# Third layer moved out of the tail into the next phase's products, with its PSUM output placed beside the picked rows; first-phase weight splits and second-tile transposes rescheduled

A Trainium2 kernel in raw Bass, reviewed for correctness before it was run.

## The reference

~~~python
import numpy as np
import jax
import jax.numpy as jnp
def _softmax(x, axis=-1):
    return jax.nn.softmax(x, axis=axis)
def _gelu(x):
    return jax.nn.gelu(x, approximate=True)
def _silu(x):
    return jax.nn.silu(x)
def _sigmoid(x):
    return jax.nn.sigmoid(x)
def _layernorm(x, axis=-1, eps=1e-05):
    m = jnp.mean(x, axis=axis, keepdims=True)
    v = jnp.var(x, axis=axis, keepdims=True)
    return (x - m) / jnp.sqrt(v + eps)
def _scatter_add(tgt, idx, src, axis=0):
    return tgt.at[idx].add(src)
def _segment_sum(src, seg, n):
    return jax.ops.segment_sum(src, seg, n)
kernel_name = 'mk_dlrm_tower_d1_rec_r8_b48892'
def setup_inputs(seed: int=0):
    np.random.seed(seed)
    _w = jnp.asarray
    def _rec_inputs():
        import jax
        import jax.numpy as jnp
        _tk = jax.random.key(seed)
        ids = jnp.stack([jax.random.randint(jax.random.fold_in(_tk, 200 + f), (2048,), 0, v, jnp.int32) for f, v in enumerate([1000, 1000, 12500, 1250, 12500, 1250, 125000, 1000, 1000, 1250, 1000, 1250, 1000, 1000, 1000, 1250, 1000, 1000, 12500, 12500, 1000, 12500, 1000, 12500, 1250, 12500])], axis=1)
        tbl_0 = 0.05 * jax.random.normal(jax.random.fold_in(_tk, 500 + 0), (1000, 128), jnp.float32)
        tbl_1 = 0.05 * jax.random.normal(jax.random.fold_in(_tk, 500 + 1), (1000, 128), jnp.float32)
        tbl_2 = 0.05 * jax.random.normal(jax.random.fold_in(_tk, 500 + 2), (12500, 128), jnp.float32)
        tbl_3 = 0.05 * jax.random.normal(jax.random.fold_in(_tk, 500 + 3), (1250, 128), jnp.float32)
        tbl_4 = 0.05 * jax.random.normal(jax.random.fold_in(_tk, 500 + 4), (12500, 128), jnp.float32)
        tbl_5 = 0.05 * jax.random.normal(jax.random.fold_in(_tk, 500 + 5), (1250, 128), jnp.float32)
        tbl_6 = 0.05 * jax.random.normal(jax.random.fold_in(_tk, 500 + 6), (125000, 128), jnp.float32)
        tbl_7 = 0.05 * jax.random.normal(jax.random.fold_in(_tk, 500 + 7), (1000, 128), jnp.float32)
        tbl_8 = 0.05 * jax.random.normal(jax.random.fold_in(_tk, 500 + 8), (1000, 128), jnp.float32)
        tbl_9 = 0.05 * jax.random.normal(jax.random.fold_in(_tk, 500 + 9), (1250, 128), jnp.float32)
        tbl_10 = 0.05 * jax.random.normal(jax.random.fold_in(_tk, 500 + 10), (1000, 128), jnp.float32)
        tbl_11 = 0.05 * jax.random.normal(jax.random.fold_in(_tk, 500 + 11), (1250, 128), jnp.float32)
        tbl_12 = 0.05 * jax.random.normal(jax.random.fold_in(_tk, 500 + 12), (1000, 128), jnp.float32)
        tbl_13 = 0.05 * jax.random.normal(jax.random.fold_in(_tk, 500 + 13), (1000, 128), jnp.float32)
        tbl_14 = 0.05 * jax.random.normal(jax.random.fold_in(_tk, 500 + 14), (1000, 128), jnp.float32)
        tbl_15 = 0.05 * jax.random.normal(jax.random.fold_in(_tk, 500 + 15), (1250, 128), jnp.float32)
        tbl_16 = 0.05 * jax.random.normal(jax.random.fold_in(_tk, 500 + 16), (1000, 128), jnp.float32)
        tbl_17 = 0.05 * jax.random.normal(jax.random.fold_in(_tk, 500 + 17), (1000, 128), jnp.float32)
        tbl_18 = 0.05 * jax.random.normal(jax.random.fold_in(_tk, 500 + 18), (12500, 128), jnp.float32)
        tbl_19 = 0.05 * jax.random.normal(jax.random.fold_in(_tk, 500 + 19), (12500, 128), jnp.float32)
        tbl_20 = 0.05 * jax.random.normal(jax.random.fold_in(_tk, 500 + 20), (1000, 128), jnp.float32)
        tbl_21 = 0.05 * jax.random.normal(jax.random.fold_in(_tk, 500 + 21), (12500, 128), jnp.float32)
        tbl_22 = 0.05 * jax.random.normal(jax.random.fold_in(_tk, 500 + 22), (1000, 128), jnp.float32)
        tbl_23 = 0.05 * jax.random.normal(jax.random.fold_in(_tk, 500 + 23), (12500, 128), jnp.float32)
        tbl_24 = 0.05 * jax.random.normal(jax.random.fold_in(_tk, 500 + 24), (1250, 128), jnp.float32)
        tbl_25 = 0.05 * jax.random.normal(jax.random.fold_in(_tk, 500 + 25), (12500, 128), jnp.float32)
        _rk = jax.random.fold_in(_tk, 7)
        r_dense_features = -0.000292821 + 1.00034 * jax.random.normal(jax.random.fold_in(_rk, 101), (2048, 128), jnp.float32)
        W_top1 = 0.0405887 * jax.random.normal(jax.random.fold_in(_tk, 801), (607, 512), jnp.float32)
        W_top2 = 0.0441942 * jax.random.normal(jax.random.fold_in(_tk, 802), (512, 256), jnp.float32)
        W_top3 = 0.0625 * jax.random.normal(jax.random.fold_in(_tk, 803), (256, 1), jnp.float32)
        b_top1 = jnp.zeros((512,), jnp.float32)
        b_top2 = jnp.zeros((256,), jnp.float32)
        return (r_dense_features, ids, tbl_0, tbl_1, tbl_2, tbl_3, tbl_4, tbl_5, tbl_6, tbl_7, tbl_8, tbl_9, tbl_10, tbl_11, tbl_12, tbl_13, tbl_14, tbl_15, tbl_16, tbl_17, tbl_18, tbl_19, tbl_20, tbl_21, tbl_22, tbl_23, tbl_24, tbl_25, W_top1, b_top1, W_top2, b_top2, W_top3)
    r_dense_features, ids, tbl_0, tbl_1, tbl_2, tbl_3, tbl_4, tbl_5, tbl_6, tbl_7, tbl_8, tbl_9, tbl_10, tbl_11, tbl_12, tbl_13, tbl_14, tbl_15, tbl_16, tbl_17, tbl_18, tbl_19, tbl_20, tbl_21, tbl_22, tbl_23, tbl_24, tbl_25, W_top1, b_top1, W_top2, b_top2, W_top3 = _rec_inputs()
    def _L0_rec_setup():
        import jax, jax.numpy as jnp
        import numpy as np
        F = 26
        _TRIU_I, _TRIU_J = np.triu_indices(F + 1, k=1)
        key = jax.random.key(seed)
        k1, k2 = jax.random.split(key)
        B, D = (4096, 128)
        dense_features = jax.random.normal(k1, (B, D), dtype=jnp.float32)
        sparse_features = jax.random.normal(k2, (B, F, D), dtype=jnp.float32)
        return {'dense_features': dense_features, 'sparse_features': sparse_features}
    _L0_rec_all = _L0_rec_setup()
    _L0_rec_in = {k: v for k, v in _L0_rec_all.items() if k in ()}
    del _L0_rec_all
    return {'r_dense_features': r_dense_features, 'ids': ids, 'tbl_0': tbl_0, 'tbl_1': tbl_1, 'tbl_2': tbl_2, 'tbl_3': tbl_3, 'tbl_4': tbl_4, 'tbl_5': tbl_5, 'tbl_6': tbl_6, 'tbl_7': tbl_7, 'tbl_8': tbl_8, 'tbl_9': tbl_9, 'tbl_10': tbl_10, 'tbl_11': tbl_11, 'tbl_12': tbl_12, 'tbl_13': tbl_13, 'tbl_14': tbl_14, 'tbl_15': tbl_15, 'tbl_16': tbl_16, 'tbl_17': tbl_17, 'tbl_18': tbl_18, 'tbl_19': tbl_19, 'tbl_20': tbl_20, 'tbl_21': tbl_21, 'tbl_22': tbl_22, 'tbl_23': tbl_23, 'tbl_24': tbl_24, 'tbl_25': tbl_25, 'W_top1': W_top1, 'b_top1': b_top1, 'W_top2': W_top2, 'b_top2': b_top2, 'W_top3': W_top3}
def reference(r_dense_features, ids, tbl_0, tbl_1, tbl_2, tbl_3, tbl_4, tbl_5, tbl_6, tbl_7, tbl_8, tbl_9, tbl_10, tbl_11, tbl_12, tbl_13, tbl_14, tbl_15, tbl_16, tbl_17, tbl_18, tbl_19, tbl_20, tbl_21, tbl_22, tbl_23, tbl_24, tbl_25, W_top1, b_top1, W_top2, b_top2, W_top3):
    import jax
    import jax.numpy as jnp
    def _L0_rec_ref(dense_features, sparse_features):
        import jax, jax.numpy as jnp
        import numpy as np
        F = 26
        _TRIU_I, _TRIU_J = np.triu_indices(F + 1, k=1)
        combined = jnp.concatenate([dense_features[:, None, :], sparse_features], axis=1)
        interactions = jnp.einsum('bfd,bgd->bfg', combined, combined)
        interactions_flat = interactions[:, _TRIU_I, _TRIU_J]
        return jnp.concatenate([dense_features, interactions_flat], axis=1)
    e = jnp.stack([tbl_0[ids[:, 0]], tbl_1[ids[:, 1]], tbl_2[ids[:, 2]], tbl_3[ids[:, 3]], tbl_4[ids[:, 4]], tbl_5[ids[:, 5]], tbl_6[ids[:, 6]], tbl_7[ids[:, 7]], tbl_8[ids[:, 8]], tbl_9[ids[:, 9]], tbl_10[ids[:, 10]], tbl_11[ids[:, 11]], tbl_12[ids[:, 12]], tbl_13[ids[:, 13]], tbl_14[ids[:, 14]], tbl_15[ids[:, 15]], tbl_16[ids[:, 16]], tbl_17[ids[:, 17]], tbl_18[ids[:, 18]], tbl_19[ids[:, 19]], tbl_20[ids[:, 20]], tbl_21[ids[:, 21]], tbl_22[ids[:, 22]], tbl_23[ids[:, 23]], tbl_24[ids[:, 24]], tbl_25[ids[:, 25]]], axis=1)
    z = _L0_rec_ref(r_dense_features, e)
    z = z.reshape(z.shape[0], -1)
    h = jnp.concatenate([z, r_dense_features], axis=1)
    h = jnp.maximum(h @ W_top1 + b_top1, 0.0)
    h = jnp.maximum(h @ W_top2 + b_top2, 0.0)
    y = h @ W_top3
    return y
_drawn_inputs = setup_inputs
def setup_inputs(seed=0):
    import zlib
    import numpy as np
    out = dict(_drawn_inputs(seed))
    spreads = {'b_top1': (0.0, 0.1), 'b_top2': (0.0, 0.1)}
    factors = {}
    for name, (base, spread) in spreads.items():
        noise = np.random.default_rng([zlib.crc32(name.encode()), seed]).standard_normal(out[name].shape)
        drawn = base * np.exp(spread * noise) if base else spread * noise
        out[name] = jnp.asarray(drawn.astype(out[name].dtype))
    for name, factor in factors.items():
        out[name] = (out[name] * factor).astype(out[name].dtype)
    return out
~~~

## The kernel before

This version passed the check below.

~~~python
from contextlib import ExitStack
import concourse.bass as bass
from concourse import mybir
F32 = mybir.dt.float32
F16 = mybir.dt.float16
F32R = mybir.dt.float32r
I32 = mybir.dt.int32
ALU = mybir.AluOpType
ACT = mybir.ActivationFunctionType
P = 128
BATCH, D = 2048, 128
VOCAB = [1000, 1000, 12500, 1250, 12500, 1250, 125000, 1000, 1000, 1250, 1000, 1250, 1000,
         1000, 1000, 1250, 1000, 1000, 12500, 12500, 1000, 12500, 1000, 12500, 1250, 12500]
H1, H2 = 512, 256
SLOTS = len(VOCAB) + 1
COLS = SLOTS - 1
PAIRS = SLOTS * COLS // 2
PAIR_START = [c * COLS - c * (c - 1) // 2 for c in range(COLS)]
PICKED = [12, 13, 14, 16, 17, 22]
NX = len(PICKED)
ROWS = 1000
VP, VQ = 125, ROWS // 125
assert all(VOCAB[f] == ROWS for f in PICKED)
HI, LO = 0, 1
BATCHES = [(0, 1, 4), (4, 1, 4), (8, 1, 4), (12, 4, 2), (19, 1, 4), (24, 1, 3)]
NB = len(BATCHES)
HB = NB // 2
assert NB % 2 == 0
ARRIVING = [s + k * step for s, step, count in BATCHES for k in range(count)]
PLACE = [sum(x[2] for x in BATCHES[:b]) for b in range(NB)]
NG = len(ARRIVING) - 1
assert sorted(ARRIVING + [f + 1 for f in PICKED]) == list(range(SLOTS))
TILES = BATCH // P
TP = 2
PHASES = TILES // TP
NS = TP * P
RING = 4
ROUNDS = TILES // RING
assert RING == 2 * TP
GT = P // 4
GROUPS = TP * GT
PITCH = 32
KZ = PAIRS // 3
M1, M2 = H1 // P, H2 // P
PIECES = NX + 4
U_Z, U_ZT, U_H1, U_H2, U_Y = 0, 4, 6, 8, 9
USES = 10
V, S = 0, 1
EMPTIER = [S, V, S, V, V, V, S, S, S, V]
CHUNKS = [range(0, 4), range(0), range(4, 6), range(6, 7), range(7, 8), range(8, 9), range(9, 10)]
assert len(CHUNKS) == NX + 1
FIRST_TILE = [range(0), range(0), range(0), range(0, 2), range(2, 4), range(4, 6)]
SECOND_TILE = [range(0, 2), range(2, 4), range(4, 5), range(5, 6), range(0)]
assert len(FIRST_TILE) == NX
def even(batches):
    return [b for b in batches if b % 2 == 0]
def odd(batches):
    return [b for b in batches if b % 2 == 1]
def emptied(engine, uses):
    return sum(e == engine for e in EMPTIER[:uses])
def dlrm_tower(nc, dense, ids, tables, w1_in, b1_in, w2_in, b2_in, w3_in, out):
    with ExitStack() as ctx:
        def sb(name, shape, dt):
            return ctx.enter_context(nc.sbuf_tensor(name, shape, dt))
        def psum(name, shape):
            return ctx.enter_context(nc.psum_tensor(name, shape, F32))
        def sem(name):
            return ctx.enter_context(nc.semaphore(name))
        ident = sb("ident", [P, P], F32)
        ident16 = sb("ident16", [P, P], F16)
        vocab_i = sb("vocab_i", [P, VQ], I32)
        vocab_f = sb("vocab_f", [P, VQ], F32)
        ids_all = sb("ids_all", [P, TILES, len(VOCAB)], I32)
        ids16 = sb("ids16", [P, NX, TILES], F16)
        ids_phase = sb("ids_phase", [P, NX, TP], F16)
        ids_tile = sb("ids_tile", [P, RING, len(VOCAB)], I32)
        arrived = sb("arrived", [P, RING, NG + 1, D], F32)
        cols = sb("cols", [P, TP, P, PITCH], F32)
        pairs = sb("pairs", [GROUPS, 4, PAIRS], F32)
        ids_wide = sb("ids_wide", [P, 2, NS], F16)
        onehot = sb("onehot", [P, 2, VQ, NS], F32R)
        table = sb("table", [P, NX, 2, VQ * D], F32R)
        h1_full = sb("h1_full", [P, M1, NS], F32)
        h2 = sb("h2", [P, M2, NS], F32)
        w1 = sb("w1", [P, 2, 4, M1, P], F32R)
        w2 = sb("w2", [P, 2, M1, M2, P], F32R)
        with nc.sbuf_tensor("prod", [P, COLS, GROUPS], F32) as prod:
            pass
        h1 = sb("h1", [P, 2, M1, NS], F32R)
        with nc.sbuf_tensor("raw", [P, 2, VQ * D], F32) as raw:
            pass
        pairs_t = sb("pairs_t", [P, 2, 3, NS], F32R)
        dense_t = sb("dense_t", [P, 2, NS], F32R)
        w3 = sb("w3", [P, M2], F32)
        b1 = sb("b1", [P, M1], F32)
        b2 = sb("b2", [P, M2], F32)
        y_all = sb("y_all", [P, TILES], F32)
        ps_ids = psum("ps_ids", [P, NS])
        ps_pick = psum("ps_pick", [P, NS])
        ps_tr = psum("ps_tr", [P, 2, 4 * P])
        ps_prod = psum("ps_prod", [P, 4, 4, P])
        s_raw = [sem("s_raw0"), sem("s_raw1")]
        s_sum = sem("s_sum")
        s_hi = sem("s_hi")
        s_lo = sem("s_lo")
        s_ids = sem("s_ids")
        s_ids16 = sem("s_ids16")
        s_ident = sem("s_ident")
        s_ident0 = sem("s_ident0")
        s_const = sem("s_const")
        s_small = sem("s_small")
        s_zero = sem("s_zero")
        s_phase = sem("s_phase")
        s_idt = [sem(f"s_idt{k}") for k in range(RING)]
        s_dense = [sem(f"s_dense{k}") for k in range(RING)]
        s_rows = [sem(f"s_rows{k}") for k in range(RING)]
        s_wide_ps = sem("s_wide_ps")
        s_wide = sem("s_wide")
        s_onehot = sem("s_onehot")
        s_pick = sem("s_pick")
        s_picked = sem("s_picked")
        s_tr = sem("s_tr")
        s_cols = [sem("s_cols_v"), sem("s_cols_s")]
        s_prod_ps = sem("s_prod_ps")
        s_prod = [sem("s_prod_v"), sem("s_prod_s")]
        s_dense_hi = sem("s_dense_hi")
        s_dense_lo = sem("s_dense_lo")
        s_pairs_hi = sem("s_pairs_hi")
        s_h1_hi = sem("s_h1_hi")
        s_h1_lo = sem("s_h1_lo")
        s_tail_ps = sem("s_tail_ps")
        s_tail = [sem("s_tail_v"), sem("s_tail_s")]
        s_turn = sem("s_turn")
        s_turn_pe = sem("s_turn_pe")
        s_out = sem("s_out")
        ids_rows = ids.rearrange("(p t) f -> p t f", t=TILES)
        dense_rows = dense.rearrange("(p t) d -> p t d", t=TILES)
        def batch_columns(t, b):
            s0, step, count = BATCHES[b]
            return cols[:, t, :, s0:s0 + (count - 1) * step + 1:step].rearrange("d p s -> d s p")
        def empty_batch(engine, copy, me, n, t, b):
            count = BATCHES[b][2]
            engine.wait_ge(s_tr, (n * TP + t) * NB + b + 1)
            copy(batch_columns(t, b), ps_tr[:, b % 2, 0:count * P].rearrange("d (s p) -> d s p", s=count)
                 ).then_inc(s_cols[me], 1)
        def empty_products(copy, t, h, done):
            b = 2 * (h % 2)
            g = t * GT + 8 * h
            for j in range(4):
                at = slice(32 * j, 32 * j + 32)
                for_j = ps_prod[at, b:b + 2, :, j * COLS:(j + 1) * COLS].rearrange("r b g c -> r (b g) c")
                last = copy(prod[at, :, g:g + 8].rearrange("r c g -> r g c"), for_j)
            last.then_inc(done, 1)
        def empty_pairs(copy, u, done):
            for c in range(8 * u, min(8 * u + 8, COLS)):
                half = slice(GROUPS * (c % 2), GROUPS * (c % 2) + GROUPS)
                bank = ps_prod[half, u % 4, (c % 8) // 2].rearrange("g (j r) -> g j r", j=4)
                start, n = PAIR_START[c], COLS - c
                last = copy(pairs[:, :, start:start + n], bank[:, :, c + 1:SLOTS])
            last.then_inc(done, 1)
        def pair_rows(u):
            thirds = range(2) if u == U_ZT else range(2, 3)
            bank = ps_prod[0:KZ, u % 4].rearrange("k a b -> k (a b)")[:, 0:len(thirds) * NS]
            return thirds, bank.rearrange("k (z j g) -> k z j g", z=len(thirds), j=4)
        def pair_part(part, thirds):
            dst = pairs_t[0:KZ, part, thirds[0]:thirds[-1] + 1, :]
            return dst.rearrange("k z (g j) -> k z j g", j=4)
        def piece(i):
            buf = raw[:, i % 2, :]
            if i < NX:
                return buf[0:VP], table[0:VP, i, HI, :], table[0:VP, i, LO, :]
            if i < NX + 3:
                k0, count, rows = [(0, 1, P), (1, 2, KZ), (3, 1, KZ)][i - NX]
                src = buf[0:rows, 0:count * H1].rearrange("p (k j m) -> p k m j", k=count, m=M1)
                return src, w1[0:rows, HI, k0:k0 + count], w1[0:rows, LO, k0:k0 + count]
            src = buf.rearrange("p (k j m) -> p k m j", k=M1, m=M2)
            return src, w2[:, HI], w2[:, LO]
        block = ctx.enter_context(nc.Block())
        @block.sync
        def _(sp):
            sp.dma_start(ids_all[:], ids_rows).then_inc(s_ids, 16)
            def load_tile(r, k, first):
                if not first:
                    sp.wait_ge(s_rows[k], 16 * NG * r)
                sp.dma_start(ids_tile[:, k, :], ids_rows[:, bass.ds(r * RING + k, 1), :].rearrange("p a f -> p (a f)")
                             ).then_inc(s_idt[k], 16)
                if not first:
                    sp.wait_ge(s_tr, (r - 1) * RING * NB + (k + 1) * NB)
                sp.dma_start(arrived[:, k, 0, :], dense_rows[:, bass.ds(r * RING + k, 1), :].rearrange("p a d -> p (a d)")
                             ).then_inc(s_dense[k], 16)
            def load_piece(i):
                if i >= 2:
                    sp.wait_ge(s_lo, i - 1)
                buf = raw[:, i % 2, :]
                if i < NX:
                    sp.dma_start(buf[0:VP], tables[PICKED[i]].rearrange("(p q) d -> p (q d)", q=VQ)
                                 ).then_inc(s_raw[i % 2], 16)
                elif i == NX:
                    sp.dma_start(buf[:, 0:H1], w1_in[0:D, :]).then_inc(s_raw[i % 2], 16)
                    sp.dma_start(buf[:, H1:2 * H1], w1_in[D + PAIRS:, :]).then_inc(s_raw[i % 2], 16)
                elif i < NX + 3:
                    k0, count = [(0, 2), (2, 1)][i - NX - 1]
                    sp.dma_start(buf[0:KZ, 0:count * H1].rearrange("p (k h) -> p k h", k=count),
                                 w1_in[D + k0 * KZ:D + (k0 + count) * KZ, :].rearrange("(k p) h -> p k h", p=KZ)
                                 ).then_inc(s_raw[i % 2], 16)
                else:
                    sp.dma_start(buf, w2_in.rearrange("(p m) h -> p (m h)", m=M1)).then_inc(s_raw[i % 2], 16)
            load_tile(0, 0, True)
            load_piece(0)
            load_tile(0, 1, True)
            sp.dma_start(w3[:], w3_in.rearrange("(p m) o -> p (m o)", m=M2)).then_inc(s_small, 16)
            sp.dma_start(b1[:], b1_in.rearrange("(p m) -> p m", m=M1)).then_inc(s_small, 16)
            sp.dma_start(b2[:], b2_in.rearrange("(p m) -> p m", m=M2)).then_inc(s_small, 16)
            for i in range(1, PIECES):
                load_piece(i)
                if i < RING - 1:
                    load_tile(0, i + 1, True)
            with sp.Fori(1, ROUNDS) as r:
                for k in range(RING):
                    load_tile(r, k, False)
            sp.wait_ge(s_tail[V], PHASES * emptied(V, USES))
            sp.dma_start(out.rearrange("(p t) o -> p (t o)", t=TILES), y_all[:]).then_inc(s_out, 16)
            sp.wait_ge(s_out, 16)
        @block.gpsimd
        def _(pool):
            nc.gpsimd.memset(ident[:], 0.0).then_inc(s_ident0, 1)
            pool.wait_ge(s_ident0, 1)
            nc.gpsimd.affine_select(out=ident[:], in_=ident[:], compare_op=ALU.not_equal, fill=1.0, base=0,
                                    pattern=[[-1, P]], channel_multiplier=1).then_inc(s_ident, 1)
            nc.gpsimd.iota(vocab_i[:], pattern=[[1, VQ]], base=0, channel_multiplier=VQ).then_inc(s_ident, 1)
            def gather_tile(r, k, first):
                pool.wait_ge(s_idt[k], 16 * (r + 1))
                if not first:
                    pool.wait_ge(s_tr, (r - 1) * RING * NB + (k + 1) * NB)
                    pool.sem_inc(s_turn, 1)
                for a in range(1, NG + 1):
                    f = ARRIVING[a] - 1
                    pool.indirect_dma_start(arrived[:, k, a, :], None, tables[f],
                                            bass.IndirectOffsetOnAxis(ids_tile[:, k, f:f + 1], 0)
                                            ).then_inc(s_rows[k], 16)
            for k in range(RING):
                gather_tile(0, k, True)
            with pool.Fori(1, ROUNDS) as r:
                for k in range(RING):
                    gather_tile(r, k, False)
        @block.tensor
        def _(pe):
            def spread_ids(n, i):
                if i == 0:
                    pe.wait_ge(s_phase, n + 1)
                if not (isinstance(n, int) and n == 0 and i == 0):
                    pe.wait_ge(s_wide, n * NX + i)
                for t in range(TP):
                    last = nc.tensor.matmul(ps_ids[:, t * P:(t + 1) * P],
                                            ids_phase[:, i, t:t + 1].to_broadcast([P, P]), ident16[:],
                                            start=True, stop=True)
                last.then_inc(s_wide_ps, 1)
            def pick_rows(n, i, first):
                pe.wait_ge(s_onehot, (n * NX + i + 1) * VQ)
                if not (first and i == 0):
                    pe.wait_ge(s_picked, n * NX + i)
                if first:
                    pe.wait_ge(s_lo, i + 1)
                for q in range(VQ):
                    for part in (HI, LO):
                        last = nc.tensor.matmul(ps_pick[:], table[0:VP, i, part, q * D:(q + 1) * D],
                                                onehot[0:VP, i % 2, q, :],
                                                start=(q == 0 and part == 0), stop=(q == VQ - 1 and part == LO))
                last.then_inc(s_pick, 1)
            def transpose_batch(r, q, t, b):
                k = q * TP + t
                if b == 0:
                    pe.wait_ge(s_rows[k], 16 * NG * (r + 1))
                    pe.wait_ge(s_dense[k], 16 * (r + 1))
                if not (isinstance(r, int) and r == 0 and k == 0 and b < 2):
                    pe.wait_ge(s_cols[b % 2], (r * RING + k) * HB + b // 2)
                for s in range(BATCHES[b][2]):
                    last = nc.tensor.transpose(ps_tr[:, b % 2, s * P:(s + 1) * P],
                                               arrived[:, k, PLACE[b] + s, :], ident[:])
                last.then_inc(s_tr, 1)
            def multiply_tile(r, q, t, first):
                n = 2 * r + q
                for e in (V, S):
                    pe.wait_ge(s_cols[e], (n * TP + t + 1) * HB)
                if t == 0:
                    pe.wait_ge(s_picked, (n + 1) * NX)
                    if first:
                        pe.wait_ge(s_zero, 1)
                    else:
                        pe.wait_ge(s_tail[V], n * emptied(V, USES))
                        pe.wait_ge(s_tail[S], n * emptied(S, USES))
                for h in range(4):
                    if not (first and t == 0 and h < 2):
                        pe.wait_ge(s_prod[h % 2], (n * TP + t) * 2 + h // 2)
                    for g in range(8):
                        s = 4 * (8 * h + g)
                        dst = ps_prod[:, 2 * (h % 2) + g // 4, g % 4, 0:4 * COLS]
                        last = nc.tensor.matmul(dst, cols[:, t, s:s + 4, :].rearrange("d p s -> d (p s)"),
                                                cols[:, t, s:s + 4, 0:COLS], start=True, stop=True)
                    last.then_inc(s_prod_ps, 1)
                    if t == 0:
                        for b in SECOND_TILE[h + 1]:
                            transpose_batch(r, q, 1, b)
            def layer(dst, weights, inputs):
                parts = [(HI, HI), (HI, LO), (LO, HI)]
                for k, (w, x) in enumerate(zip(weights, inputs)):
                    for a, b in parts:
                        last = nc.tensor.matmul(dst, w[:, a], x[:, b], start=(k == 0 and (a, b) == parts[0]),
                                                stop=(k == len(inputs) - 1 and (a, b) == parts[-1]))
                return last
            def tail(n, chunk):
                base = [n * emptied(e, USES) for e in (V, S)]
                for u in CHUNKS[chunk]:
                    bank = ps_prod[:, u % 4].rearrange("p a b -> p (a b)")
                    if u >= 4:
                        e = EMPTIER[u - 4]
                        pe.wait_ge(s_tail[e], base[e] + emptied(e, u - 3))
                    if u == U_Z:
                        pe.wait_ge(s_prod[0], (n + 1) * TP * 2)
                        pe.wait_ge(s_prod[1], (n + 1) * TP * 2)
                    if u in (U_ZT, U_H1, U_Y):
                        pe.wait_ge(s_tail[V], base[V] + emptied(V, u))
                        pe.wait_ge(s_tail[S], base[S] + emptied(S, u))
                    if U_ZT <= u < U_H1:
                        pe.sem_inc(s_turn_pe, 1)
                    if u == U_H1:
                        pe.wait_ge(s_dense_lo, n + 1)
                    if u == U_H2:
                        pe.wait_ge(s_h1_lo, (n + 1) * M1)
                    if u < U_ZT:
                        for c in range(8 * u, min(8 * u + 8, COLS), 2):
                            last = nc.tensor.transpose(ps_prod[:, u % 4, (c % 8) // 2, :],
                                                       prod[:, c:c + 2, :].rearrange("r c g -> r (c g)"), ident[:])
                    elif u < U_H1:
                        thirds, dst = pair_rows(u)
                        for z, k in enumerate(thirds):
                            for j in range(4):
                                last = nc.tensor.transpose(dst[:, z, j, :], pairs[:, j, k * KZ:(k + 1) * KZ],
                                                           ident[0:GROUPS, 0:GROUPS])
                    elif u < U_H2:
                        for z in range(2):
                            m = 2 * (u - U_H1) + z
                            last = layer(bank[:, z * NS:(z + 1) * NS],
                                         [w1[:, :, 0, m, :]] + [w1[0:KZ, :, k + 1, m, :] for k in range(3)],
                                         [dense_t[:]] + [pairs_t[0:KZ, :, k, :] for k in range(3)])
                    elif u < U_Y:
                        for m in range(M2):
                            last = layer(bank[:, m * NS:(m + 1) * NS],
                                         [w2[:, :, k, m, :] for k in range(M1)], [h1[:, :, k, :] for k in range(M1)])
                    else:
                        for t in range(TP):
                            for k in range(M2):
                                last = nc.tensor.matmul(bank[:, t:t + 1], h2[:, k, t * P:(t + 1) * P],
                                                        w3[:, k:k + 1], start=(k == 0), stop=(k == M2 - 1))
                    last.then_inc(s_tail_ps, 1)
            def picks(r, q, first):
                n = 2 * r + q
                for i in range(NX):
                    if i + 2 < NX:
                        spread_ids(n, i + 2)
                    pick_rows(n, i, first)
                    if not first:
                        tail(n - 1, i)
                    for b in FIRST_TILE[i]:
                        transpose_batch(r, q, 0, b)
                for b in SECOND_TILE[0]:
                    transpose_batch(r, q, 1, b)
                if not first:
                    tail(n - 1, NX)
            def tiles(r, q, first, last):
                n = 2 * r + q
                for t in range(TP):
                    if not last:
                        spread_ids(n + 1, t)
                    multiply_tile(r, q, t, first)
            pe.wait_ge(s_const, 2)
            spread_ids(0, 0)
            spread_ids(0, 1)
            picks(0, 0, True)
            tiles(0, 0, True, False)
            pe.wait_ge(s_small, 16 * 3)
            pe.wait_ge(s_lo, PIECES)
            picks(0, 1, False)
            with pe.Fori(1, ROUNDS) as r:
                tiles(r - 1, 1, False, False)
                picks(r, 0, False)
                tiles(r, 0, False, False)
                picks(r, 1, False)
            tiles(ROUNDS - 1, 1, False, True)
            for chunk in range(len(CHUNKS)):
                tail(PHASES - 1, chunk)
        @block.vector
        def _(dve):
            copy = nc.vector.tensor_copy
            def one_hot(n, i, first):
                for q in range(VQ):
                    if q == 0:
                        dve.wait_ge(s_wide, n * NX + i + 1)
                        if not (first and i < 2):
                            dve.wait_ge(s_pick, n * NX + i - 1)
                    nc.vector.tensor_scalar(onehot[0:VP, i % 2, q, :], ids_wide[0:VP, i % 2, :],
                                            vocab_f[0:VP, q:q + 1], None, ALU.is_equal).then_inc(s_onehot, 1)
            def split_piece(i):
                src, hi, lo = piece(i)
                if i == NX:
                    dve.wait_ge(s_raw[i % 2], 16 * (i // 2 + 2))
                    nc.vector.tensor_tensor(raw[:, i % 2, 0:H1], raw[:, i % 2, 0:H1], raw[:, i % 2, H1:2 * H1],
                                            ALU.add).then_inc(s_sum, 1)
                dve.wait_ge(s_hi, i + 1)
                nc.vector.tensor_tensor(lo, src, hi.bitcast(F32), ALU.subtract).then_inc(s_lo, 1)
            def empty_tail(n, chunk):
                for u in CHUNKS[chunk]:
                    bank = ps_prod[:, u % 4].rearrange("p g c -> p (g c)")
                    if U_H1 <= u < U_H2:
                        for m in range(2 * (u - U_H1), 2 * (u - U_H1) + 2):
                            dve.wait_ge(s_h1_hi, n * M1 + m + 1)
                            nc.vector.tensor_tensor(h1[:, LO, m, :], h1_full[:, m, :], h1[:, HI, m, :].bitcast(F32),
                                                    ALU.subtract).then_inc(s_h1_lo, 1)
                    if EMPTIER[u] != V:
                        continue
                    dve.wait_ge(s_tail_ps, n * USES + u + 1)
                    if u < U_ZT:
                        empty_pairs(copy, u, s_tail[V])
                    elif u < U_H1:
                        thirds, src = pair_rows(u)
                        dve.wait_ge(s_pairs_hi, n * 2 + (u - U_ZT) + 1)
                        for z, k in enumerate(thirds):
                            last = nc.vector.tensor_tensor(pair_part(LO, [k])[:, 0], src[:, z],
                                                           pair_part(HI, [k])[:, 0].bitcast(F32), ALU.subtract)
                        last.then_inc(s_tail[V], 1)
                    else:
                        copy(y_all[:, bass.ds(n * TP, TP)], bank[:, 0:TP]).then_inc(s_tail[V], 1)
            def stage_ids(n):
                if not (isinstance(n, int) and n == 0):
                    dve.wait_ge(s_wide_ps, n * NX)
                copy(ids_phase[:], ids16[:, :, bass.ds(n * TP, TP)]).then_inc(s_phase, 1)
            def picks(n, first):
                for i in range(NX):
                    if first and 0 < i < NX - 1:
                        split_piece(i + 1)
                    if not first:
                        empty_tail(n - 1, i)
                    if i + 2 < NX:
                        one_hot(n, i + 2, first)
                    for b in even(FIRST_TILE[i]):
                        empty_batch(dve, copy, V, n, 0, b)
                for b in even(SECOND_TILE[0]):
                    empty_batch(dve, copy, V, n, 1, b)
                if not first:
                    empty_tail(n - 1, NX)
            def tiles(n, last):
                if not last:
                    stage_ids(n + 1)
                for t in range(TP):
                    for h in (0, 2):
                        dve.wait_ge(s_prod_ps, n * TP * 4 + 4 * t + h + 1)
                        empty_products(copy, t, h, s_prod[0])
                        if isinstance(n, int) and n == 0:
                            split_piece(NX + 2 * t + h // 2)
                        if t == 0:
                            for b in even(SECOND_TILE[h + 1]) + even(SECOND_TILE[h + 2]):
                                empty_batch(dve, copy, V, n, 1, b)
                        if not last and (t, h) in ((0, 2), (1, 0)):
                            one_hot(n + 1, t, False)
                dve.wait_ge(s_dense_hi, n + 1)
                nc.vector.tensor_tensor(dense_t[:, LO].rearrange("d (t p) -> d t p", t=TP), cols[:, :, :, 0],
                                        dense_t[:, HI].bitcast(F32).rearrange("d (t p) -> d t p", t=TP),
                                        ALU.subtract).then_inc(s_dense_lo, 1)
            dve.wait_ge(s_ident, 2)
            copy(ident16[:], ident[:]).then_inc(s_const, 1)
            nc.vector.memset(cols[:, :, :, SLOTS:PITCH], 0.0).then_inc(s_zero, 1)
            copy(vocab_f[:], vocab_i[:]).then_inc(s_const, 1)
            dve.wait_ge(s_ids, 16)
            for i, f in enumerate(PICKED):
                copy(ids16[:, i, :], ids_all[:, :, f]).then_inc(s_ids16, 1)
            dve.wait_ge(s_ids16, NX)
            dve.wait_ge(s_const, 2)
            dve.wait_ge(s_small, 16 * 3)
            stage_ids(0)
            split_piece(0)
            one_hot(0, 0, True)
            split_piece(1)
            one_hot(0, 1, True)
            picks(0, True)
            tiles(0, False)
            picks(1, False)
            with dve.Fori(2, PHASES) as n:
                tiles(n - 1, False)
                picks(n, False)
            tiles(PHASES - 1, True)
            for chunk in range(len(CHUNKS)):
                empty_tail(PHASES - 1, chunk)
        @block.scalar
        def _(act):
            copy = nc.scalar.copy
            def widen(n, i, first):
                act.wait_ge(s_wide_ps, n * NX + i + 1)
                if not (first and i < 2):
                    act.wait_ge(s_onehot, (n * NX + i - 1) * VQ)
                copy(ids_wide[:, i % 2, :], ps_ids[:]).then_inc(s_wide, 1)
            def split_piece(i):
                src, hi, lo = piece(i)
                if i == NX:
                    act.wait_ge(s_sum, 1)
                else:
                    act.wait_ge(s_raw[i % 2], 16 * (i // 2 + 1 + (i > NX and (i - NX) % 2 == 0)))
                copy(hi, src).then_inc(s_hi, 1)
            def empty_tail(n, chunk):
                for u in CHUNKS[chunk]:
                    bank = ps_prod[:, u % 4].rearrange("p g c -> p (g c)")
                    if U_ZT <= u < U_H1:
                        thirds, src = pair_rows(u)
                        act.wait_ge(s_tail_ps, n * USES + u + 1)
                        for z, k in enumerate(thirds):
                            last = copy(pair_part(HI, [k])[:, 0], src[:, z])
                        last.then_inc(s_pairs_hi, 1)
                    if EMPTIER[u] != S:
                        continue
                    act.wait_ge(s_tail_ps, n * USES + u + 1)
                    if u < U_ZT:
                        empty_pairs(copy, u, s_tail[S])
                    elif u == U_H2:
                        for m in range(M2):
                            last = nc.scalar.activation(h2[:, m, :], bank[:, m * NS:(m + 1) * NS], ACT.Relu,
                                                        bias=b2[:, m:m + 1])
                        last.then_inc(s_tail[S], 1)
                    else:
                        tiles = range(2 * (u - U_H1), 2 * (u - U_H1) + 2)
                        for z, m in enumerate(tiles):
                            last = nc.scalar.activation(h1_full[:, m, :], bank[:, z * NS:(z + 1) * NS], ACT.Relu,
                                                        bias=b1[:, m:m + 1])
                        last.then_inc(s_tail[S], 1)
                        act.wait_ge(s_tail[S], n * emptied(S, USES) + emptied(S, u + 1))
                        for m in tiles:
                            copy(h1[:, HI, m, :], h1_full[:, m, :]).then_inc(s_h1_hi, 1)
            def picks(n, first):
                for i in range(NX):
                    if first and 0 < i < NX - 1:
                        split_piece(i + 1)
                    if i + 2 < NX:
                        widen(n, i + 2, first)
                    act.wait_ge(s_pick, n * NX + i + 1)
                    copy(cols[:, :, :, PICKED[i] + 1], ps_pick[:].rearrange("d (t p) -> d t p", t=TP)
                         ).then_inc(s_picked, 1)
                    if not first:
                        empty_tail(n - 1, i)
                    for b in odd(FIRST_TILE[i]):
                        empty_batch(act, copy, S, n, 0, b)
                for b in odd(SECOND_TILE[0]):
                    empty_batch(act, copy, S, n, 1, b)
                if not first:
                    empty_tail(n - 1, NX)
            def tiles(n, last):
                for t in range(TP):
                    if not last:
                        widen(n + 1, t, False)
                    for h in range(4):
                        if h % 2:
                            act.wait_ge(s_prod_ps, n * TP * 4 + 4 * t + h + 1)
                            empty_products(copy, t, h, s_prod[1])
                            if isinstance(n, int) and n == 0:
                                split_piece(NX + 2 * t + h // 2)
                        if t == 0:
                            for b in odd(SECOND_TILE[h + 1]):
                                empty_batch(act, copy, S, n, 1, b)
                if isinstance(n, int) and n == 0:
                    act.wait_ge(s_lo, PIECES)
                copy(dense_t[:, HI].rearrange("d (t p) -> d t p", t=TP), cols[:, :, :, 0]).then_inc(s_dense_hi, 1)
            act.wait_ge(s_small, 16 * 3)
            split_piece(0)
            widen(0, 0, True)
            split_piece(1)
            widen(0, 1, True)
            picks(0, True)
            tiles(0, False)
            picks(1, False)
            with act.Fori(2, PHASES) as n:
                tiles(n - 1, False)
                picks(n, False)
            tiles(PHASES - 1, True)
            for chunk in range(len(CHUNKS)):
                empty_tail(PHASES - 1, chunk)
def kernel(**inputs):
    import numpy as _np
    import concourse.bacc as _bacc
    from concourse import mybir as _mybir
    from concourse.bass_utils import run_bass_kernel_spmd as _run
    nc = _bacc.Bacc("TRN2", target_bir_lowering=False, num_devices=1)
    arrays, args = {}, {}
    names = ["r_dense_features", "ids"] + [f"tbl_{f}" for f in range(len(VOCAB))]
    for name in names + ["W_top1", "b_top1", "W_top2", "b_top2", "W_top3"]:
        a = _np.ascontiguousarray(inputs[name])
        arrays[f"in_{name}_dram"] = a
        args[name] = nc.dram_tensor(f"in_{name}_dram", a.shape, _mybir.dt.from_np(a.dtype), kind="ExternalInput").ap()
    out = nc.dram_tensor("out_0_dram", (BATCH, 1), F32, kind="ExternalOutput").ap()
    dlrm_tower(nc, args["r_dense_features"], args["ids"], [args[f"tbl_{f}"] for f in range(len(VOCAB))],
               args["W_top1"], args["b_top1"], args["W_top2"], args["b_top2"], args["W_top3"], out)
    r = _run(nc, [arrays], core_ids=[0])
    return r.results[0]["out_0_dram"]
~~~

## The change

The last layer of the tower no longer ends each tail. It runs one phase later, between the pair products of the two tiles, so the tensor engine does not wait for the second layer's activation at the end of the picks. Its two result columns go to the unused half of the PSUM bank that holds the picked rows, with semaphores `s_y_ps` and `s_y` of their own. In the first phase the remaining weight pieces are split right after the picks, and the second tile is transposed after the first tile's products. In later phases the vector engine also builds the third one-hot before it empties the first chunk of the tail.

~~~diff
--- before.py
+++ after.py
@@ -42,16 +42,17 @@
 PITCH = 32
 KZ = PAIRS // 3
 M1, M2 = H1 // P, H2 // P
 PIECES = NX + 4
-U_Z, U_ZT, U_H1, U_H2, U_Y = 0, 4, 6, 8, 9
-USES = 10
+U_Z, U_ZT, U_H1, U_H2 = 0, 4, 6, 8
+USES = 9
 V, S = 0, 1
-EMPTIER = [S, V, S, V, V, V, S, S, S, V]
-CHUNKS = [range(0, 4), range(0), range(4, 6), range(6, 7), range(7, 8), range(8, 9), range(9, 10)]
-assert len(CHUNKS) == NX + 1
+EMPTIER = [S, V, S, V, V, V, S, S, S]
+CHUNKS = [range(0, 4), range(0), range(4, 6), range(6, 7), range(7, 8), range(8, 9)]
+assert len(CHUNKS) == NX
 FIRST_TILE = [range(0), range(0), range(0), range(0, 2), range(2, 4), range(4, 6)]
 SECOND_TILE = [range(0, 2), range(2, 4), range(4, 5), range(5, 6), range(0)]
+SECOND_AT_START = [range(0)] * 4 + [range(NB)]
 assert len(FIRST_TILE) == NX
 def even(batches):
     return [b for b in batches if b % 2 == 0]
 def odd(batches):
@@ -95,9 +96,10 @@
         b1 = sb("b1", [P, M1], F32)
         b2 = sb("b2", [P, M2], F32)
         y_all = sb("y_all", [P, TILES], F32)
         ps_ids = psum("ps_ids", [P, NS])
-        ps_pick = psum("ps_pick", [P, NS])
+        ps_pick_y = psum("ps_pick_y", [P, 2, NS])
+        ps_pick, ps_y = ps_pick_y[:, 0, :], ps_pick_y[:, 1, 0:TP]
         ps_tr = psum("ps_tr", [P, 2, 4 * P])
         ps_prod = psum("ps_prod", [P, 4, 4, P])
         s_raw = [sem("s_raw0"), sem("s_raw1")]
         s_sum = sem("s_sum")
@@ -129,8 +131,10 @@
         s_h1_hi = sem("s_h1_hi")
         s_h1_lo = sem("s_h1_lo")
         s_tail_ps = sem("s_tail_ps")
         s_tail = [sem("s_tail_v"), sem("s_tail_s")]
+        s_y_ps = sem("s_y_ps")
+        s_y = sem("s_y")
         s_turn = sem("s_turn")
         s_turn_pe = sem("s_turn_pe")
         s_out = sem("s_out")
         ids_rows = ids.rearrange("(p t) f -> p t f", t=TILES)
@@ -217,9 +221,9 @@
                     load_tile(0, i + 1, True)
             with sp.Fori(1, ROUNDS) as r:
                 for k in range(RING):
                     load_tile(r, k, False)
-            sp.wait_ge(s_tail[V], PHASES * emptied(V, USES))
+            sp.wait_ge(s_y, PHASES)
             sp.dma_start(out.rearrange("(p t) o -> p (t o)", t=TILES), y_all[:]).then_inc(s_out, 16)
             sp.wait_ge(s_out, 16)
         @block.gpsimd
         def _(pool):
@@ -262,9 +266,9 @@
                 if first:
                     pe.wait_ge(s_lo, i + 1)
                 for q in range(VQ):
                     for part in (HI, LO):
-                        last = nc.tensor.matmul(ps_pick[:], table[0:VP, i, part, q * D:(q + 1) * D],
+                        last = nc.tensor.matmul(ps_pick, table[0:VP, i, part, q * D:(q + 1) * D],
                                                 onehot[0:VP, i % 2, q, :],
                                                 start=(q == 0 and part == 0), stop=(q == VQ - 1 and part == LO))
                 last.then_inc(s_pick, 1)
             def transpose_batch(r, q, t, b):
@@ -298,9 +302,9 @@
                         last = nc.tensor.matmul(dst, cols[:, t, s:s + 4, :].rearrange("d p s -> d (p s)"),
                                                 cols[:, t, s:s + 4, 0:COLS], start=True, stop=True)
                     last.then_inc(s_prod_ps, 1)
                     if t == 0:
-                        for b in SECOND_TILE[h + 1]:
+                        for b in (SECOND_AT_START if first else SECOND_TILE)[h + 1]:
                             transpose_batch(r, q, 1, b)
             def layer(dst, weights, inputs):
                 parts = [(HI, HI), (HI, LO), (LO, HI)]
                 for k, (w, x) in enumerate(zip(weights, inputs)):
@@ -317,9 +321,9 @@
                         pe.wait_ge(s_tail[e], base[e] + emptied(e, u - 3))
                     if u == U_Z:
                         pe.wait_ge(s_prod[0], (n + 1) * TP * 2)
                         pe.wait_ge(s_prod[1], (n + 1) * TP * 2)
-                    if u in (U_ZT, U_H1, U_Y):
+                    if u in (U_ZT, U_H1):
                         pe.wait_ge(s_tail[V], base[V] + emptied(V, u))
                         pe.wait_ge(s_tail[S], base[S] + emptied(S, u))
                     if U_ZT <= u < U_H1:
                         pe.sem_inc(s_turn_pe, 1)
@@ -342,18 +346,22 @@
                             m = 2 * (u - U_H1) + z
                             last = layer(bank[:, z * NS:(z + 1) * NS],
                                          [w1[:, :, 0, m, :]] + [w1[0:KZ, :, k + 1, m, :] for k in range(3)],
                                          [dense_t[:]] + [pairs_t[0:KZ, :, k, :] for k in range(3)])
-                    elif u < U_Y:
+                    else:
                         for m in range(M2):
                             last = layer(bank[:, m * NS:(m + 1) * NS],
                                          [w2[:, :, k, m, :] for k in range(M1)], [h1[:, :, k, :] for k in range(M1)])
-                    else:
-                        for t in range(TP):
-                            for k in range(M2):
-                                last = nc.tensor.matmul(bank[:, t:t + 1], h2[:, k, t * P:(t + 1) * P],
-                                                        w3[:, k:k + 1], start=(k == 0), stop=(k == M2 - 1))
                     last.then_inc(s_tail_ps, 1)
+            def third_layer(n):
+                pe.wait_ge(s_tail[S], (n + 1) * emptied(S, USES))
+                if not (isinstance(n, int) and n == 0):
+                    pe.wait_ge(s_y, n)
+                for t in range(TP):
+                    for k in range(M2):
+                        last = nc.tensor.matmul(ps_y[:, t:t + 1], h2[:, k, t * P:(t + 1) * P], w3[:, k:k + 1],
+                                                start=(k == 0), stop=(k == M2 - 1))
+                last.then_inc(s_y_ps, 1)
             def picks(r, q, first):
                 n = 2 * r + q
                 for i in range(NX):
                     if i + 2 < NX:
@@ -362,18 +370,18 @@
                     if not first:
                         tail(n - 1, i)
                     for b in FIRST_TILE[i]:
                         transpose_batch(r, q, 0, b)
-                for b in SECOND_TILE[0]:
+                for b in (SECOND_AT_START if first else SECOND_TILE)[0]:
                     transpose_batch(r, q, 1, b)
-                if not first:
-                    tail(n - 1, NX)
             def tiles(r, q, first, last):
                 n = 2 * r + q
                 for t in range(TP):
                     if not last:
                         spread_ids(n + 1, t)
                     multiply_tile(r, q, t, first)
+                    if t == 0 and not first:
+                        third_layer(n - 1)
             pe.wait_ge(s_const, 2)
             spread_ids(0, 0)
             spread_ids(0, 1)
             picks(0, 0, True)
@@ -388,8 +396,9 @@
                 picks(r, 1, False)
             tiles(ROUNDS - 1, 1, False, True)
             for chunk in range(len(CHUNKS)):
                 tail(PHASES - 1, chunk)
+            third_layer(PHASES - 1)
         @block.vector
         def _(dve):
             copy = nc.vector.tensor_copy
             def one_hot(n, i, first):
@@ -420,47 +429,52 @@
                         continue
                     dve.wait_ge(s_tail_ps, n * USES + u + 1)
                     if u < U_ZT:
                         empty_pairs(copy, u, s_tail[V])
-                    elif u < U_H1:
+                    else:
                         thirds, src = pair_rows(u)
                         dve.wait_ge(s_pairs_hi, n * 2 + (u - U_ZT) + 1)
                         for z, k in enumerate(thirds):
                             last = nc.vector.tensor_tensor(pair_part(LO, [k])[:, 0], src[:, z],
                                                            pair_part(HI, [k])[:, 0].bitcast(F32), ALU.subtract)
                         last.then_inc(s_tail[V], 1)
-                    else:
-                        copy(y_all[:, bass.ds(n * TP, TP)], bank[:, 0:TP]).then_inc(s_tail[V], 1)
+            def empty_results(n):
+                dve.wait_ge(s_y_ps, n + 1)
+                copy(y_all[:, bass.ds(n * TP, TP)], ps_y).then_inc(s_y, 1)
             def stage_ids(n):
                 if not (isinstance(n, int) and n == 0):
                     dve.wait_ge(s_wide_ps, n * NX)
                 copy(ids_phase[:], ids16[:, :, bass.ds(n * TP, TP)]).then_inc(s_phase, 1)
             def picks(n, first):
                 for i in range(NX):
                     if first and 0 < i < NX - 1:
                         split_piece(i + 1)
-                    if not first:
+                    if not first and i > 0:
                         empty_tail(n - 1, i)
                     if i + 2 < NX:
                         one_hot(n, i + 2, first)
+                    if not first and i == 0:
+                        empty_tail(n - 1, i)
                     for b in even(FIRST_TILE[i]):
                         empty_batch(dve, copy, V, n, 0, b)
-                for b in even(SECOND_TILE[0]):
+                if first:
+                    for i in range(NX, PIECES):
+                        split_piece(i)
+                for b in even((SECOND_AT_START if first else SECOND_TILE)[0]):
                     empty_batch(dve, copy, V, n, 1, b)
-                if not first:
-                    empty_tail(n - 1, NX)
-            def tiles(n, last):
+            def tiles(n, first, last):
+                second = SECOND_AT_START if first else SECOND_TILE
                 if not last:
                     stage_ids(n + 1)
                 for t in range(TP):
                     for h in (0, 2):
                         dve.wait_ge(s_prod_ps, n * TP * 4 + 4 * t + h + 1)
                         empty_products(copy, t, h, s_prod[0])
-                        if isinstance(n, int) and n == 0:
-                            split_piece(NX + 2 * t + h // 2)
                         if t == 0:
-                            for b in even(SECOND_TILE[h + 1]) + even(SECOND_TILE[h + 2]):
+                            for b in even(second[h + 1]) + even(second[h + 2]):
                                 empty_batch(dve, copy, V, n, 1, b)
+                        if not first and (t, h) == (1, 0):
+                            empty_results(n - 1)
                         if not last and (t, h) in ((0, 2), (1, 0)):
                             one_hot(n + 1, t, False)
                 dve.wait_ge(s_dense_hi, n + 1)
                 nc.vector.tensor_tensor(dense_t[:, LO].rearrange("d (t p) -> d t p", t=TP), cols[:, :, :, 0],
@@ -481,16 +495,17 @@
             one_hot(0, 0, True)
             split_piece(1)
             one_hot(0, 1, True)
             picks(0, True)
-            tiles(0, False)
+            tiles(0, True, False)
             picks(1, False)
             with dve.Fori(2, PHASES) as n:
-                tiles(n - 1, False)
+                tiles(n - 1, False, False)
                 picks(n, False)
-            tiles(PHASES - 1, True)
+            tiles(PHASES - 1, False, True)
             for chunk in range(len(CHUNKS)):
                 empty_tail(PHASES - 1, chunk)
+            empty_results(PHASES - 1)
         @block.scalar
         def _(act):
             copy = nc.scalar.copy
             def widen(n, i, first):
@@ -539,46 +554,46 @@
                         split_piece(i + 1)
                     if i + 2 < NX:
                         widen(n, i + 2, first)
                     act.wait_ge(s_pick, n * NX + i + 1)
-                    copy(cols[:, :, :, PICKED[i] + 1], ps_pick[:].rearrange("d (t p) -> d t p", t=TP)
+                    copy(cols[:, :, :, PICKED[i] + 1], ps_pick.rearrange("d (t p) -> d t p", t=TP)
                          ).then_inc(s_picked, 1)
                     if not first:
                         empty_tail(n - 1, i)
                     for b in odd(FIRST_TILE[i]):
                         empty_batch(act, copy, S, n, 0, b)
-                for b in odd(SECOND_TILE[0]):
+                if first:
+                    for i in range(NX, PIECES):
+                        split_piece(i)
+                for b in odd((SECOND_AT_START if first else SECOND_TILE)[0]):
                     empty_batch(act, copy, S, n, 1, b)
-                if not first:
-                    empty_tail(n - 1, NX)
-            def tiles(n, last):
+            def tiles(n, first, last):
+                second = SECOND_AT_START if first else SECOND_TILE
                 for t in range(TP):
                     if not last:
                         widen(n + 1, t, False)
                     for h in range(4):
                         if h % 2:
                             act.wait_ge(s_prod_ps, n * TP * 4 + 4 * t + h + 1)
                             empty_products(copy, t, h, s_prod[1])
-                            if isinstance(n, int) and n == 0:
-                                split_piece(NX + 2 * t + h // 2)
                         if t == 0:
-                            for b in odd(SECOND_TILE[h + 1]):
+                            for b in odd(second[h + 1]):
                                 empty_batch(act, copy, S, n, 1, b)
-                if isinstance(n, int) and n == 0:
+                if first:
                     act.wait_ge(s_lo, PIECES)
                 copy(dense_t[:, HI].rearrange("d (t p) -> d t p", t=TP), cols[:, :, :, 0]).then_inc(s_dense_hi, 1)
             act.wait_ge(s_small, 16 * 3)
             split_piece(0)
             widen(0, 0, True)
             split_piece(1)
             widen(0, 1, True)
             picks(0, True)
-            tiles(0, False)
+            tiles(0, True, False)
             picks(1, False)
             with act.Fori(2, PHASES) as n:
-                tiles(n - 1, False)
+                tiles(n - 1, False, False)
                 picks(n, False)
-            tiles(PHASES - 1, True)
+            tiles(PHASES - 1, False, True)
             for chunk in range(len(CHUNKS)):
                 empty_tail(PHASES - 1, chunk)
 def kernel(**inputs):
     import numpy as _np
~~~

## The check

The check is the build for the chip, then a run in the instruction-level simulator with its race detector on. The run must end, and the outputs must be finite and agree with the reference within bounds. The ways it can end:

A. it passes
B. a data race: two accesses to the same memory (SBUF, PSUM or DRAM) that nothing orders, a PSUM bank conflict among them
C. a semaphore race: a wait that different increments can meet, or an increment or clear that is not ordered with a wait and can change what the wait sees
D. deadlock or hang: instructions wait on each other for ever, whether the build finds the cycle, the simulator stops, or the run times out
E. NaN or inf turns up in an output or on the way
F. wrong values: finite, but they differ from the reference by more than the check allows
G. a read of memory that was never written or still holds another tile's data, or an access out of bounds
H. the build refuses the kernel: no space, an operand or instruction that the hardware rules do not allow, or a check of the builder such as low-precision accumulation
I. the chip stops the program with an error

## The review, before the run

**PSUM layout.** `ps_pick_y` is [128, 2, 256] fp32, exactly 2 KiB per partition. `ps_pick` and `ps_y` are therefore two halves of one bank. The total stays at 1 + 1 + 2 + 4 = 8 banks. The Trainium skill's PSUM page says that different columns of one bank still collide, so this bank must be ordered as a unit.

**Order on the shared bank, tiles(n):**
- ACT's last read of `ps_pick` precedes `third_layer(n - 1)`. `multiply_tile` at t=0 waits `s_picked, (n + 1) * NX`. Safe.
- The PE write of `ps_y` precedes the DVE read through `s_y_ps, n + 1`. Safe.
- The DVE read of `ps_y` precedes the next `third_layer` through `pe.wait_ge(s_y, n)`. Safe.
- The DVE read of `ps_y` against `pick_rows(n + 1, 0)`, which writes the same bank, is doubtful.

Work the last pair with n=1. On (t,h)=(0,2) DVE runs `one_hot(2, 0)`, which brings `s_onehot` to 104. On (1,0) it runs `empty_products` (`s_prod[0]` = 7), then `empty_results(0)`, then `one_hot(2, 1)` (`s_onehot` = 112).

After `third_layer(0)`, PE waits as follows before `pick_rows(2, 0)`:
- `s_wide` ≥ 13, then 14
- `s_cols` ≥ 12
- `s_prod` up to 7
- `s_onehot` ≥ 104
- `s_picked` ≥ 12

The DVE increments among these all come before `empty_results(0)`. ACT gives no indirect edge: `widen(2, 1)` waits only `s_wide_ps` ≥ 14 and `s_onehot` ≥ 96, and its products wait only for PE. PE first waits for `s_onehot` ≥ 112, which covers the read, in `pick_rows(2, 1)`, one pick too late.

So a `start=True` matmul into the bank is unordered with DVE's read of it. ACT's read of `ps_pick` for (2, 0) is unordered with it as well. The bytes are disjoint, and in time the read should finish well before the pick, because the h=2 and h=3 products come between. A detector that goes by semaphores and banks would report it; one that goes by bytes or by overlap in time would not. The old kernel ordered every bank strictly.

**Accumulation.** `third_layer` finishes column 0 before column 1's start flag clears the bank's bits. No pick group is open then. Safe.

**h2.** ACT rewrites it at u=8 of the next tail, after `s_tail_ps`. PE issues that increment after `third_layer`. Safe.

**Tail counts.** USES=9 gives V 4 (u=1,3,4,5) and S 5 (u=0,2,6,7,8). All bases use `emptied(e, USES)`. u=8 takes bank 0 after u=4. Safe.

**s_y.** `empty_results` runs for 0..6 in tiles(1..7) and once at the end, which makes 8 = PHASES. PE's first loop trip waits for 0, which holds at once. Safe.

**First-phase splits.** `s_raw[0]` reaches 80 for piece 6 and 96 for piece 8; `s_raw[1]` reaches 64 and 80. Loads wait `s_lo, i - 1`. ACT and DVE both split 6..9 after the picks, and neither needs a later PE step. `raw` lies under `pairs_t` and `dense_t`; ACT's `s_lo, PIECES` wait still guards the first write there.

**Second tile at start.** All six batches follow h=3. DVE empties 0, 2, 4 after h=2, and ACT empties 1, 3, 5 after h=3. Each reaches `s_cols` = 6. Safe.

**Moved one-hot.** `one_hot(n, 2)` needs `widen(n, 2)` and `pick_rows(n, 0)`. Neither needs DVE's chunk 0, so there is no cycle.

**Numerics and shapes.** These are the same matmuls on the same operands, and both `ps_y` columns are written before the read.

**Least trust:** `empty_results(n - 1)` at (1,0) against `pick_rows(n + 1, 0)`. The missing edge is an `s_y` wait, or the read placed before `empty_products`.

A 33%, B 57%, C 2%, D 3%, E 1%, F 1%, G 1%, H 2%, I 0%

Forecast: B

## The result

The version failed with a data race.

~~~text
PsumBankConflict: PSUM bank conflict (core 0): PE WRITE(ps_pick_y) and the earlier DVE READ(ps_pick_y) both use PSUM bank 1, partitions 0-31, and nothing orders them: the earlier instruction is DVE instruction #186 and engine PE is only synchronized with DVE instructions through #185. Two engines may not access one 2048-byte PSUM bank within the same 32-partition quadrant at the same time, reads included and whether or not their bytes overlap (here partitions 0-127 on DVE and 0-127 on PE): the bank is one single-ported RAM per partition and the hardware does not arbitrate. On trn2 the NEFF runs to completion and NRT reports TRAINIUM_NC_ERROR_TYPE_PSUM_COLLISION (NRT_EXEC_COMPLETED_WITH_ERR, code 1004), a colliding read can return corrupted data and a colliding Activation or DVE write is mostly dropped; measured for every pairing of a PE write, an Activation read or write and a DVE read or write in one block, clean across quadrants and across banks. Order the two with a semaphore wait, or put them on different banks. (neuron-cc's scheduler fences such pairs, in a pass concourse does not run; Tile serializes the accesses to each PSUM bank.)
Prior Instruction I-2726 : DVE TensorCopy out=[dt.float32@y_all_set:R[DVE_tmp_2733][[16, 128], [1, 2]]] in=[dt.float32@ps_pick_y_set+256:[[512, 128], [1, 2]]]  update:S[s_y]++1
Current Instruction I-1417 :  PE Matmult wait:S[s_picked]>=R[PE_tmp_1404] out=[dt.float32@ps_pick_y_set:[[512, 128], [1, 256]]] in=[dt.float32r@onehot_set:[[4096, 125], [1, 256]], dt.float32r@table_set:[[12288, 125], [1, 128]]] start_tensor_calc=True stop_tensor_calc=False tile_size=(128, 128) tile_position=(0, 0) 
~~~

## The repair

A later version passed the same check. Against the failing version:

~~~diff
--- before.py
+++ after.py
@@ -265,6 +265,8 @@
                     pe.wait_ge(s_picked, n * NX + i)
                 if first:
                     pe.wait_ge(s_lo, i + 1)
+                if i == 0 and not (isinstance(n, int) and n < 2):
+                    pe.wait_ge(s_y, n - 1)
                 for q in range(VQ):
                     for part in (HI, LO):
                         last = nc.tensor.matmul(ps_pick, table[0:VP, i, part, q * D:(q + 1) * D],
~~~

## Why

The cause is the change to the PSUM layout together with where the new read stands. `ps_pick_y = psum("ps_pick_y", [P, 2, NS])` fills one 2 KiB bank. `ps_pick` is columns 0-255, and `ps_y` is two columns starting at 256. The tool's operands match this: the DVE read is at `ps_pick_y_set+256` with `[1, 2]`, and the PE write is at `ps_pick_y_set` with `[1, 256]`.

The read is `copy(y_all[:, bass.ds(n * TP, TP)], ps_y)` in `empty_results`. The write is the first matmul of `pick_rows`, which has start set and stop clear.

**Which trip.** Count the DVE compute instructions from 1, leaving out the waits:
- The setup and the first two one-hots end at 28, and `picks(0, True)` ends at 72.
- `tiles(0, True, False)` ends at 109, and `picks(1, False)` ends at 162.
- In the first loop trip, `tiles(1, …)` runs `stage_ids` (163), the t=0, h=0 products (167) and batches 2 and 4 (169).
- It then runs the t=0, h=2 products (173), `one_hot(2, 0)` (181) and the t=1, h=0 products (185).
- `empty_results(0)` is 186, the number in the message.

**What PE has seen by then.** On PE, `third_layer(0)` follows tile 0's products. PE then runs `spread_ids(2, 1)`, tile 1's products, `spread_ids(2, 2)` and `pick_rows(2, 0)`.

The latest DVE instruction PE has waited for is reached by `s_prod[0]` ≥ 7, at h=2 of tile 1. The fourth copy of the t=1, h=0 products raises it, and that is #185. `pick_rows(2, 0)` waits for `s_onehot` ≥ 104, which reaches only #181, and for `s_picked` ≥ 12, which comes from ACT. ACT has no wait in this stretch that reaches #186. PE is thus synchronized through #185, one short of the read, as the tool says.

The next `s_onehot` level, 112, follows the read on DVE, but the first PE wait for it is in `pick_rows(2, 1)`. Earlier picks are not exposed, because `tiles(0, …)` has no third layer and so nothing reads `ps_y` before n=1.

**Existing waits.** `pe.wait_ge(s_y, n)` in `third_layer` orders one write of `ps_y` after the previous read of it. It does not protect the bank from the picks that come between them.

**The repair.** It adds `pe.wait_ge(s_y, n - 1)` to `pick_rows` for i=0 from n=2 on. `tiles(n - 1)` runs `empty_results(n - 2)`, which raises `s_y` to n - 1. For n=2 PE waits for 1, which is #186; for n=7 it waits for 6. Later picks of the phase follow in PE's order.

The same wait also orders ACT's read of `ps_pick` after the DVE read, because ACT waits for `s_pick`, which PE raises only afterwards. The guard `n < 2` skips the two phases with no earlier read.

This is a real ordering edge, so it cures the fault and does not merely silence the check. It adds no cycle. Before its read DVE needs tile 1's h=0 products and `s_y_ps`, and PE issues both before the new wait. Both added lines belong to the cure.

**Not settled.** The message reports one conflict, so the failing run does not show whether others followed. The repaired version passed, so the check found none after the edge was added. Moving the read ahead of `empty_products` at (1,0), so that `s_prod[0]` ≥ 7 would cover it, is not run.

## On a chip

It could do harm: the Trainium skill's PSUM page says that a PE write and a VectorE read on one bank and quadrant at the same time raise `PSUM_COLLISION` (status 1004), even at disjoint columns, and that the colliding read mostly returns wrong data, here the results in `y_all`. In the code's usual timing the two may never meet, since sixteen product matmuls of tile 1 stand between `s_prod[0]` ≥ 7 and the pick, but no semaphore guarantees it; no chip run is shown.

## The review in hindsight

The review was right and named the exact pair. The step that decided it was listing every PE wait between `third_layer(0)` and `pick_rows(2, 0)` and checking each against the position of `empty_results(0)` on DVE: "The DVE increments among these all come before `empty_results(0)`." It also saw that `s_onehot` ≥ 112 comes "one pick too late", and it named the `s_y` wait that the repair uses.

One weak step remains. It held back 33% for a pass because a detector that goes "by bytes or by overlap in time" would not report the pair. The PSUM page, which the review had already cited, makes bank and quadrant the unit, and the check is stated to have a race detector for accesses that nothing orders. Both pointed to B more firmly than 57%.

## What to carry to other kernels

When a second result moves into the free columns of a PSUM bank, list every access to the whole bank by every engine and find the wait that orders each pair of accesses by different engines, since disjoint columns do not help. A wait that guards the new buffer against its own next write need not cover the bank's other tenant. For each pair, take the latest instruction of the earlier engine that the later engine's waits reach, directly or through a third engine, and check whether it stands before or after the access on the earlier engine. One instruction too early is enough to fail.
